# Ordering of the last hidden-pair ReLU against the Vector engine's maximum in the FP8 feed-forward phase

A Trainium2 kernel in raw Bass, reviewed for correctness before it was run.

## The reference

~~~python
import numpy as np
import jax
import jax.numpy as jnp
def _softmax(x, axis=-1):
    return jax.nn.softmax(x, axis=axis)
def _gelu(x):
    return jax.nn.gelu(x, approximate=True)
def _silu(x):
    return jax.nn.silu(x)
def _sigmoid(x):
    return jax.nn.sigmoid(x)
def _layernorm(x, axis=-1, eps=1e-05):
    m = jnp.mean(x, axis=axis, keepdims=True)
    v = jnp.var(x, axis=axis, keepdims=True)
    return (x - m) / jnp.sqrt(v + eps)
def _scatter_add(tgt, idx, src, axis=0):
    return tgt.at[idx].add(src)
def _segment_sum(src, seg, n):
    return jax.ops.segment_sum(src, seg, n)
kernel_name = 'mk_flamingo_gated_d2_seqx_r4_17af46'
def setup_inputs(seed: int=0):
    np.random.seed(seed)
    _w = jnp.asarray
    def _rec_inputs():
        import jax
        import jax.numpy as jnp
        _rk = jax.random.key(seed)
        x = -0.0002928 + 1 * jax.random.normal(jax.random.fold_in(_rk, 1), (8, 256, 512), jnp.float32)
        _lenS = 256 - jax.random.randint(jax.random.fold_in(_rk, 7), (8,), 0, max(1, 256 // 4) + 1, jnp.int32)
        _lenS2 = 256 - jax.random.randint(jax.random.fold_in(_rk, 8), (8,), 0, max(1, 256 // 4) + 1, jnp.int32)
        _ctx_2048P = jax.random.normal(jax.random.fold_in(_rk, 11), (8, 16, 512), jnp.float32)
        _ctx_2048c = jax.random.dirichlet(jax.random.fold_in(_rk, 511), 0.3 * jnp.ones((16,), jnp.float32), (8, 256))
        _ctx_2048t = jnp.einsum('bsk,bkd->bsd', _ctx_2048c, _ctx_2048P)
        _ctx_2048t = _ctx_2048t * jax.lax.rsqrt(jnp.mean(jnp.square(_ctx_2048t)) + 1e-12) * 0.953939
        ctx_2048 = -1.39393e-06 + 0.999914 * (_ctx_2048t + 0.3 * jax.random.normal(jax.random.fold_in(_rk, 611), (8, 256, 512), jnp.float32))
        fside_S2_0 = -0.00337071 + 1.01897 * jax.random.normal(jax.random.fold_in(_rk, 13), (256,), jnp.float32)
        _validS = jnp.arange(256)[None, :] < _lenS[:, None]
        _validS2 = jnp.arange(256)[None, :] < _lenS2[:, None]
        _causal = jnp.tril(jnp.ones((256, 256), dtype=bool))
        mask_Bx1x2048_fk1 = jnp.where(jnp.ones((8, 1, 512), dtype=bool), 1.0, 0.0).astype(jnp.float32)
        _g = jax.random.normal(jax.random.fold_in(_rk, 9001), (2, 2), jnp.float32)
        _g = jnp.sign(_g) * jnp.maximum(jnp.abs(_g), 1.0) + (_g == 0) * 1.0
        g_xattn = _g[0]
        g_ffn = _g[1]
        return (x, ctx_2048, fside_S2_0, mask_Bx1x2048_fk1, g_xattn, g_ffn)
    x, ctx_2048, fside_S2_0, mask_Bx1x2048_fk1, g_xattn, g_ffn = _rec_inputs()
    def _L0_xattn_setup():
        import math
        import jax, jax.numpy as jnp
        import numpy as np
        SIZE = 256
        HEADS = 16
        HEAD_DIM = SIZE // HEADS
        B, T, S = (2, 512, 512)
        NEG = 1000000.0
        key = jax.random.key(seed)
        ks = jax.random.split(key, 10)
        target = jax.random.normal(ks[0], (B, SIZE, T), dtype=jnp.float32)
        source = jax.random.normal(ks[1], (B, SIZE, S), dtype=jnp.float32)
        target_mask = (jax.random.uniform(ks[2], (B, 1, T)) > 0.1).astype(jnp.float32)
        source_mask = (jax.random.uniform(ks[3], (B, 1, S)) > 0.1).astype(jnp.float32)
        scale = 1.0 / math.sqrt(SIZE)
        Wq = jax.random.normal(ks[4], (SIZE, SIZE), dtype=jnp.float32) * scale
        Wk = jax.random.normal(ks[5], (SIZE, SIZE), dtype=jnp.float32) * scale
        Wv = jax.random.normal(ks[6], (SIZE, SIZE), dtype=jnp.float32) * scale
        bq = jax.random.normal(ks[7], (SIZE,), dtype=jnp.float32) * 0.01
        bk = jax.random.normal(ks[8], (SIZE,), dtype=jnp.float32) * 0.01
        bv = jax.random.normal(ks[9], (SIZE,), dtype=jnp.float32) * 0.01
        return {'target': target, 'source': source, 'target_mask': target_mask, 'source_mask': source_mask, 'Wq': Wq, 'bq': bq, 'Wk': Wk, 'bk': bk, 'Wv': Wv, 'bv': bv}
    _L0_xattn_all = _L0_xattn_setup()
    _L0_xattn_in = {k: v for k, v in _L0_xattn_all.items() if k in ('Wq', 'bq', 'Wk', 'bk', 'Wv', 'bv')}
    del _L0_xattn_all
    def _L0_ffn_setup():
        import jax, jax.numpy as jnp
        import numpy as np
        EPS = 1e-05
        def _quant_weight(w):
            scale = jnp.mean(jnp.abs(w)) + EPS
            wq = jnp.clip(jnp.round(w / scale), -1.0, 1.0) * scale
            return w + jax.lax.stop_gradient(wq - w)
        def _quant_act(x):
            scale = jnp.maximum(jnp.max(jnp.abs(x), axis=-1, keepdims=True), EPS) / 127.0
            xq = jnp.clip(jnp.round(x / scale), -128.0, 127.0) * scale
            return x + jax.lax.stop_gradient(xq - x)
        def bitlinear(x, w):
            return jnp.einsum('bsi,oi->bso', _quant_act(x), _quant_weight(w))
        key = jax.random.key(seed)
        k1, k2, k3, k4 = jax.random.split(key, 4)
        d_model, d_ff = (512, 2048)
        B, S = (4, 512)
        x = jax.random.normal(k1, (B, S, d_model), dtype=jnp.float32)
        w_gate = jax.random.normal(k2, (d_ff, d_model), dtype=jnp.float32) * 0.02
        w_up = jax.random.normal(k3, (d_ff, d_model), dtype=jnp.float32) * 0.02
        w_down = jax.random.normal(k4, (d_model, d_ff), dtype=jnp.float32) * 0.02
        return {'x': x, 'w_gate': w_gate, 'w_up': w_up, 'w_down': w_down}
    _L0_ffn_all = _L0_ffn_setup()
    _L0_ffn_in = {k: v for k, v in _L0_ffn_all.items() if k in ('w_gate', 'w_up', 'w_down')}
    del _L0_ffn_all
    def _L1_xattn_setup():
        import jax, jax.numpy as jnp
        import numpy as np
        key = jax.random.key(seed)
        ks = jax.random.split(key, 5)
        B, D, L, NH = (2, 256, 512, 8)
        H = D // NH
        return {'v': jax.random.normal(ks[0], (B, D, L), jnp.float32), 'k': jax.random.normal(ks[1], (H, L), jnp.float32) * 0.1, 'bias': jax.random.normal(ks[2], (D,), jnp.float32), 'x1': jax.random.normal(ks[3], (B, D, L), jnp.float32), 'x2': jax.random.normal(ks[4], (B, D, L), jnp.float32), 'num_heads': NH}
    _L1_xattn_all = _L1_xattn_setup()
    _L1_xattn_in = {k: v for k, v in _L1_xattn_all.items() if k in ('k',)}
    del _L1_xattn_all
    def _L1_ffn_setup():
        import jax, jax.numpy as jnp
        import numpy as np
        FP8_MAX = 448.0
        def _fp8_matmul(x2d, w):
            scale_x = jnp.maximum(jnp.max(jnp.abs(x2d)) / FP8_MAX, 1e-06)
            scale_w = jnp.maximum(jnp.max(jnp.abs(w)) / FP8_MAX, 1e-06)
            x8 = (x2d / scale_x).astype(jnp.float8_e4m3fn)
            w8 = (w / scale_w).astype(jnp.float8_e4m3fn)
            out = jnp.matmul(x8.astype(x2d.dtype), w8.astype(x2d.dtype).T)
            return out * (scale_x * scale_w)
        key = jax.random.key(seed)
        k1, k2, k3 = jax.random.split(key, 3)
        dim = 512
        B, S = (4, 512)
        x = jax.random.normal(k1, (B, S, dim), dtype=jnp.float32)
        std = 0.5 * dim ** (-0.5)
        w_fc = jax.random.normal(k2, (4 * dim, dim), dtype=jnp.float32) * std
        w_proj = jax.random.normal(k3, (dim, 4 * dim), dtype=jnp.float32) * std
        return {'x': x, 'w_fc': w_fc, 'w_proj': w_proj}
    _L1_ffn_all = _L1_ffn_setup()
    _L1_ffn_in = {k: v for k, v in _L1_ffn_all.items() if k in ('w_fc', 'w_proj')}
    del _L1_ffn_all
    return {'x': x, 'ctx_2048': ctx_2048, 'fside_S2_0': fside_S2_0, 'mask_Bx1x2048_fk1': mask_Bx1x2048_fk1, 'g_xattn': g_xattn, 'g_ffn': g_ffn, 'L0_xattn_Wq': _L0_xattn_in['Wq'], 'L0_xattn_bq': _L0_xattn_in['bq'], 'L0_xattn_Wk': _L0_xattn_in['Wk'], 'L0_xattn_bk': _L0_xattn_in['bk'], 'L0_xattn_Wv': _L0_xattn_in['Wv'], 'L0_xattn_bv': _L0_xattn_in['bv'], 'L0_ffn_w_gate': _L0_ffn_in['w_gate'], 'L0_ffn_w_up': _L0_ffn_in['w_up'], 'L0_ffn_w_down': _L0_ffn_in['w_down'], 'L1_xattn_k': _L1_xattn_in['k'], 'L1_ffn_w_fc': _L1_ffn_in['w_fc'], 'L1_ffn_w_proj': _L1_ffn_in['w_proj']}
def reference(x, ctx_2048, fside_S2_0, mask_Bx1x2048_fk1, g_xattn, g_ffn, L0_xattn_Wq, L0_xattn_bq, L0_xattn_Wk, L0_xattn_bk, L0_xattn_Wv, L0_xattn_bv, L0_ffn_w_gate, L0_ffn_w_up, L0_ffn_w_down, L1_xattn_k, L1_ffn_w_fc, L1_ffn_w_proj):
    import jax
    import jax.numpy as jnp
    def _L0_xattn_ref(target, source, target_mask, source_mask, Wq, bq, Wk, bk, Wv, bv):
        import math
        import jax, jax.numpy as jnp
        import numpy as np
        SIZE = 256
        HEADS = 16
        HEAD_DIM = SIZE // HEADS
        B, T, S = (2, 512, 512)
        NEG = 1000000.0
        b, _, t = target.shape
        s = source.shape[-1]
        q = jnp.einsum('oc,bct->bot', Wq, target) + bq[None, :, None]
        k = jnp.einsum('oc,bcs->bos', Wk, source) + bk[None, :, None]
        v = jnp.einsum('oc,bcs->bos', Wv, source) + bv[None, :, None]
        q = q.reshape(b, HEADS, HEAD_DIM, t)
        k = k.reshape(b, HEADS, HEAD_DIM, s)
        v = v.reshape(b, HEADS, HEAD_DIM, s)
        dot = jnp.einsum('bhdt,bhds->bhts', q, k) / math.sqrt(HEAD_DIM)
        mask = target_mask[:, :, :, None] * source_mask[:, :, None, :]
        dot = mask * dot - (1.0 - mask) * NEG
        amap = jax.nn.softmax(dot, axis=-1) * mask
        out = jnp.einsum('bhts,bhds->bhdt', amap, v)
        return out.reshape(b, HEADS * HEAD_DIM, t)
    def _L0_ffn_ref(x, w_gate, w_up, w_down):
        import jax, jax.numpy as jnp
        import numpy as np
        EPS = 1e-05
        def _quant_weight(w):
            scale = jnp.mean(jnp.abs(w)) + EPS
            wq = jnp.clip(jnp.round(w / scale), -1.0, 1.0) * scale
            return w + jax.lax.stop_gradient(wq - w)
        def _quant_act(x):
            scale = jnp.maximum(jnp.max(jnp.abs(x), axis=-1, keepdims=True), EPS) / 127.0
            xq = jnp.clip(jnp.round(x / scale), -128.0, 127.0) * scale
            return x + jax.lax.stop_gradient(xq - x)
        def bitlinear(x, w):
            return jnp.einsum('bsi,oi->bso', _quant_act(x), _quant_weight(w))
        gate = jax.nn.sigmoid(bitlinear(x, w_gate))
        up = bitlinear(x, w_up)
        h = gate * up
        return bitlinear(h, w_down)
    def _L1_xattn_ref(v, k, bias, x1, x2, num_heads):
        import jax, jax.numpy as jnp
        import numpy as np
        B, D, L = v.shape
        H = D // num_heads
        fft_size = 2 * L
        vr = v.reshape(B, H, num_heads, L)
        x1r = x1.reshape(B, H, num_heads, L)
        x2r = x2.reshape(B, H, num_heads, L)
        kv = vr[:, :, :, None, :] * x2r[:, :, None, :, :]
        k_f = jnp.fft.rfft(k.astype(jnp.float32), n=fft_size)
        y = jnp.fft.irfft(jnp.fft.rfft(kv, n=fft_size) * k_f[None, :, None, None, :], n=fft_size)[..., :L]
        skip = bias.astype(jnp.float32).reshape(H, num_heads)[None, :, :, None, None]
        y = y + kv * skip
        out = jnp.einsum('bhijl,bhil->bhjl', y, x1r)
        return out.reshape(B, D, L)
    def _L1_ffn_ref(x, w_fc, w_proj):
        import jax, jax.numpy as jnp
        import numpy as np
        FP8_MAX = 448.0
        def _fp8_matmul(x2d, w):
            scale_x = jnp.maximum(jnp.max(jnp.abs(x2d)) / FP8_MAX, 1e-06)
            scale_w = jnp.maximum(jnp.max(jnp.abs(w)) / FP8_MAX, 1e-06)
            x8 = (x2d / scale_x).astype(jnp.float8_e4m3fn)
            w8 = (w / scale_w).astype(jnp.float8_e4m3fn)
            out = jnp.matmul(x8.astype(x2d.dtype), w8.astype(x2d.dtype).T)
            return out * (scale_x * scale_w)
        shape = x.shape
        x2d = x.reshape(-1, shape[-1])
        h = _fp8_matmul(x2d, w_fc)
        h = jnp.square(jax.nn.relu(h))
        out = _fp8_matmul(h, w_proj)
        return out.reshape(*shape[:-1], -1)
    x = x + jnp.tanh(g_xattn[0]) * _L0_xattn_ref(_layernorm(x, axis=-1), ctx_2048, mask_Bx1x2048_fk1, mask_Bx1x2048_fk1, L0_xattn_Wq, L0_xattn_bq, L0_xattn_Wk, L0_xattn_bk, L0_xattn_Wv, L0_xattn_bv)
    x = x + jnp.tanh(g_ffn[0]) * _L0_ffn_ref(_layernorm(x, axis=-1), L0_ffn_w_gate, L0_ffn_w_up, L0_ffn_w_down)
    x = x + jnp.tanh(g_xattn[1]) * _L1_xattn_ref(_layernorm(x, axis=-1), L1_xattn_k, fside_S2_0, ctx_2048, ctx_2048, 8)
    x = x + jnp.tanh(g_ffn[1]) * _L1_ffn_ref(_layernorm(x, axis=-1), L1_ffn_w_fc, L1_ffn_w_proj)
    return x
_drawn_inputs = setup_inputs
def setup_inputs(seed=0):
    import zlib
    import numpy as np
    out = dict(_drawn_inputs(seed))
    spreads = {'g_ffn': (-1.0, 0.6)}
    factors = {'L0_xattn_bq': 64.0, 'L0_xattn_bk': 64.0, 'L0_xattn_bv': 39.736, 'L0_ffn_w_gate': 5.656}
    for name, (base, spread) in spreads.items():
        noise = np.random.default_rng([zlib.crc32(name.encode()), seed]).standard_normal(out[name].shape)
        drawn = base * np.exp(spread * noise) if base else spread * noise
        out[name] = jnp.asarray(drawn.astype(out[name].dtype))
    for name, factor in factors.items():
        out[name] = (out[name] * factor).astype(out[name].dtype)
    return out
~~~

## The kernel before

This version failed with a data race:

~~~text
PsumBankConflict: PSUM bank conflict (core 0): Activation READ(ps_fp8) and the earlier DVE READ(ps_fp8) both use PSUM bank 2, partitions 0-31, and nothing orders them: the earlier instruction is DVE instruction #1622 and engine Activation is only synchronized with DVE instructions through #1590. Two engines may not access one 2048-byte PSUM bank within the same 32-partition quadrant at the same time, reads included and whether or not their bytes overlap (here partitions 0-127 on DVE and 0-127 on Activation): the bank is one single-ported RAM per partition and the hardware does not arbitrate. On trn2 the NEFF runs to completion and NRT reports TRAINIUM_NC_ERROR_TYPE_PSUM_COLLISION (NRT_EXEC_COMPLETED_WITH_ERR, code 1004), a colliding read can return corrupted data and a colliding Activation or DVE write is mostly dropped; measured for every pairing of a PE write, an Activation read or write and a DVE read or write in one block, clean across quadrants and across banks. Order the two with a semaphore wait, or put them on different banks. (neuron-cc's scheduler fences such pairs, in a pass concourse does not run; Tile serializes the accesses to each PSUM bank.)
Prior Instruction I-8636 : DVE TensorReduce wait:S[z_done]>=32 out=[dt.float32@z_mx_set+31:[[32, 128], [1, 1]]] in=[dt.float32@ps_fp8_set+1024:[[4096, 128], [1, 1024]]] op=AluOpType.max axis=AxisListType.X  update:S[mx8_part]++1
[cut]
~~~

Parts that the change does not touch are left out, as marked.

~~~python
from contextlib import ExitStack
import concourse.bass as bass
from concourse import mybir
F32 = mybir.dt.float32
BF16 = mybir.dt.bfloat16
ALU = mybir.AluOpType
ACT = mybir.ActivationFunctionType
AX = mybir.AxisListType
P = 128
B = 8
C = 256
L = 512
CT = C // P
LT = L // P
ROWT = B * CT
HEADS, HD = 16, 16
UH = 8
NEG = 1.0e6
FF = 2048
MAGIC = 1.5 * 2.0 ** 23
QEPS = 1e-5
LN_EPS = 1e-5
Q_PART = (0, 0, 1, 1, 0, 2)
K_PART = (0, 1, 0, 1, 2, 0)
BLOCKS = len(Q_PART)
MASK_ROW = BLOCKS * HD
MAX_ROW = MASK_ROW + BLOCKS
EXTRA = BLOCKS + 2
# ... lines 29 to 36 left out
LN_STEPS = ROWT + 7
# ... lines 38 to 58 left out
def phase_setup(core, ctx, A):
    nc = core.nc
    with ExitStack() as free:
        def sb(name, shape, dt):
            return free.enter_context(nc.sbuf_tensor(name, shape, dt))
        def sem(name):
            return ctx.enter_context(nc.semaphore(name))
# ... lines 66 to 116 left out
def phase_project(core, ctx, A):
    nc, X = core.nc, core.X
    with ExitStack() as free:
        def sb(name, shape, dt):
            return free.enter_context(nc.sbuf_tensor(name, shape, dt))
        def sem(name):
            return ctx.enter_context(nc.semaphore(name))
# ... lines 124 to 141 left out
        ps = free.enter_context(nc.psum_tensor("ps_a", [P, 8, L], F32))
# ... lines 143 to 156 left out
        N = B // 2
# ... lines 158 to 353 left out
def phase_attention(core, ctx, A):
    nc, X = core.nc, core.X
    DW = UH * L // P
    with ExitStack() as free:
        def sb(name, shape, dt):
            return free.enter_context(nc.sbuf_tensor(name, shape, dt))
        def sem(name):
            return ctx.enter_context(nc.semaphore(name))
        Q = sb("q_stack", [P, 4, UH, L], BF16)
        K = sb("k_stack", [P, 4, UH, L], BF16)
        V = sb("v_all", [P, 2, LT, HEADS, HD + 1], F32)
# ... lines 365 to 374 left out
        S = free.enter_context(nc.psum_tensor("ps_s", [P, 4, L], F32))
        M = free.enter_context(nc.psum_tensor("ps_m", [P, 2, L], F32))
        O = free.enter_context(nc.psum_tensor("ps_o", [P, L], F32))
        R = free.enter_context(nc.psum_tensor("ps_r", [P, L], F32))
        RT = R[:].bitcast(BF16)
# ... lines 380 to 393 left out
        STEPS = 2 * LT
        TILES = UH * LT
        EACH = TILES // STEPS
        AHEAD = 2
        DEN_STEP, STATS_STEP = 2, 7
        TURN_STEP = STEPS - AHEAD
        LOADS = 16 * (2 * BLOCKS + 2)
# ... lines 401 to 684 left out
KT = FF // P
NCH = FF // L
FP8_MAX = 448.0
GROUP = 8
NGRP = C // GROUP
# ... lines 690 to 701 left out
def phase_bitlinear(core, ctx, A):
    nc, X = core.nc, core.X
    with ExitStack() as free:
        def sb(name, shape, dt):
            return free.enter_context(nc.sbuf_tensor(name, shape, dt))
        def sem(name):
            return ctx.enter_context(nc.semaphore(name))
# ... lines 709 to 717 left out
        G = free.enter_context(nc.psum_tensor("ps_g", [P, 2, 2, L], F32))
        XTP = free.enter_context(nc.psum_tensor("ps_xt", [P, 2 * L], BF16))
        HTP = free.enter_context(nc.psum_tensor("ps_ht", [P, 2, 2 * L], BF16))
        D = free.enter_context(nc.psum_tensor("ps_d", [P, L], F32))
# ... lines 722 to 935 left out
def phase_longconv(core, ctx, A):
    nc, X = core.nc, core.X
    with ExitStack() as free:
        def sb(name, shape, dt):
            return free.enter_context(nc.sbuf_tensor(name, shape, dt))
        def sem(name):
            return ctx.enter_context(nc.semaphore(name))
# ... lines 943 to 946 left out
        T = sb("toeplitz_sb", [P, 2, L], F32)
# ... lines 948 to 957 left out
        Y = free.enter_context(nc.psum_tensor("ps_y", [P, 2, LT, L], F32))
# ... lines 959 to 1026 left out
        ALL = [P, LT * B, GROUP, GROUP]
# ... lines 1028 to 1046 left out
                    nc.scalar.activation(w8a[:, par, :], w8f[:, par, :], ACT.Abs).then_inc(w8_abs, 1)
                over_tiles(act, NGRP, tile)
            @block.gpsimd
            def _(pool):
                def weights(g, par):
                    pool.wait_ge(w8_shifted, g + 1)
                    pool.wait_ge(w8_all, 1)
                    dst = core.w8[:, par].rearrange("p a b -> p (a b)")[:, bass.ds((L // 2) * (g - par), L)]
                    nc.gpsimd.tensor_tensor(dst, w8f[:, par, :], w8a[:, par, :], ALU.subtract).then_inc(w8_ready, 1)
                def tile(g, par, first, last):
                    if not early(g):
                        pool.wait_ge(y_done, g - 1)
                    pool.wait_ge(w8_all, 1)
                    nc.gpsimd.tensor_tensor(kv[:, par].rearrange("p l (b i j) -> p (l b) i j", b=B, i=GROUP),
                                            group(vT, g).unsqueeze(3).to_broadcast(ALL),
                                            group(cT, g).unsqueeze(2).to_broadcast(ALL), ALU.mult)\
                        .then_inc(kv_ready, 1)
                    if not first:
                        weights(g - 1, 1 - par)
                    if last:
                        weights(g, par)
                over_tiles(pool, NGRP, tile)
            @block.tensor
            def _(pe):
                def tile(g, par, first, last):
                    pe.wait_ge(T_loaded[par], 8 * (g - par) + 16)
                    if not early(g):
                        pe.wait_ge(z_ready, g - 1)
                    pe.wait_ge(kv_ready, g + 1)
                    for lt in range(LT):
                        for m in range(lt + 1):
                            mm = nc.tensor.matmul(Y[:, par, lt, :], T[:, par, (lt - m) * P:(lt - m + 1) * P],
                                                  kv[:, par, m, :], start=(m == 0), stop=(m == lt))
                    mm.then_inc(y_done, 1)
                over_tiles(pe, NGRP, tile)
            @block.vector
            def _(dve):
                def tile(g, par, first, last):
                    if not first:
                        dve.wait_ge(gain_ready, g)
                    nc.vector.tensor_tensor(gate[:, 0], group(vT, g), group(cT, g), ALU.mult).then_inc(gate_ready, 1)
                    dve.wait_ge(w8_abs, g + 1)
                    nc.vector.tensor_scalar(w8a[:, par, :], w8a[:, par, :], w8s[:, R20, par:par + 1], FLOOR8,
                                            ALU.mult, ALU.max).then_inc(w8_anchored, 1)
                    dve.wait_ge(gate_ready, g + 1)
                    bias_i = biasr[:, bass.ds(GROUP * g, GROUP)].unsqueeze(1).to_broadcast([P, LT * B, GROUP])
                    if not first:
                        dve.wait_ge(skip_ready, g)
                    nc.vector.tensor_tensor(gate[:, 1], gate[:, 0], bias_i, ALU.mult).then_inc(gain_ready, 1)
                    dve.wait_ge(w8_anchored, g + 1)
                    nc.vector.scalar_tensor_tensor(w8f[:, par, :], w8f[:, par, :], w8s[:, RC, par:par + 1],
                                                   w8a[:, par, :], ALU.mult, ALU.add).then_inc(w8_shifted, 1)
                    dve.wait_ge(gain_ready, g + 1)
                    if not first:
                        dve.wait_ge(skipj_ready, g)
                    nc.vector.tensor_reduce(skip[:], gate[:, 1], AX.X, ALU.add).then_inc(skip_ready, 1)
                    dve.wait_ge(y_done, g + 1)
                    if not first:
                        dve.wait_ge(red_ready, g)
                    nc.vector.tensor_tensor(z[:], Y[:, par].rearrange("p l (b i j) -> p (l b) i j", b=B, i=GROUP),
                                            group(cT, g).unsqueeze(3).to_broadcast(ALL), ALU.mult).then_inc(z_ready, 1)
                    dve.wait_ge(skip_ready, g + 1)
                    if not first:
                        dve.wait_ge(o_ready, g)
                    nc.vector.tensor_tensor(skip_j[:], group(cT, g),
                                            skip[:].unsqueeze(2).to_broadcast([P, LT * B, GROUP]), ALU.mult)\
                        .then_inc(skipj_ready, 1)
                    dve.wait_ge(z_ready, g + 1)
                    nc.vector.tensor_reduce(red[:], z[:].rearrange("p n i j -> p n j i"), AX.X, ALU.add)\
                        .then_inc(red_ready, 1)
                    dve.wait_ge(red_ready, g + 1)
                    dve.wait_ge(skipj_ready, g + 1)
                    nc.vector.tensor_tensor(group(vT, g), red[:], skip_j[:], ALU.add).then_inc(o_ready, 1)
                over_tiles(dve, NGRP, tile)
        with nc.Block() as block:
            @block.tensor
            def _(pe):
                def tile(t, par, first, last):
                    if not early(t):
                        pe.wait_ge(xl_updated, t - 1)
                    pe.wait_ge(o_copied, t + 1)
                    for lt in range(LT):
                        mm = nc.tensor.transpose(Y[:, par, 0, lt * P:(lt + 1) * P], kv[:, par, 0, lt * P:(lt + 1) * P],
                                                 core.ident[:])
                    mm.then_inc(o_turned, 1)
                over_tiles(pe, ROWT, tile)
            @block.scalar
            def _(act):
                def tile(t, par, first, last):
                    if not early(t):
                        act.wait_ge(o_turned, t - 1)
                    act.wait_ge(w8_all, 1)
                    src = vT[:].rearrange("p l b (ct c) -> p l (b ct) c", ct=CT)[:, :, bass.ds(t, 1), :]
                    nc.scalar.activation(kv[:, par, 0:1].rearrange("p a (l c) -> p l a c", l=LT), src, ACT.Copy)\
                        .then_inc(o_copied, 1)
                over_tiles(act, ROWT, tile)
            @block.vector
            def _(dve):
                def tile(t, par, first, last):
                    dve.wait_ge(o_turned, t + 1)
                    xt = X[:, bass.ds(t, 1), :]
                    nc.vector.scalar_tensor_tensor(xt, Y[:, par, 0:1, :], core.tanh_g[:, 1:2], xt, ALU.mult, ALU.add)\
                        .then_inc(xl_updated, 1)
                    if not first:
                        statistics(t - 1)
                    if last:
                        statistics(t)
                def statistics(t):
                    dve.wait_ge(xl_updated, t + 1)
                    dve.wait_ge(w8_all, 1)
                    row_stats(core, t)
                over_tiles(dve, ROWT, tile)
TWO20 = 2.0 ** 20
FLOOR8 = 1.5 * 2.0 ** 14
SCALE_MIN = 1e-6
RING = 4
H_RING = 8
def phase_fp8_layer(core, ctx, A, out):
    nc, X = core.nc, core.X
    NRC = ROWT // 4
    XP = ROWT // 2
    HT = NRC * KT
    NP = HT // 2
    PER = KT // 2
    NZ = HT - 2
    FR = 3
    with ExitStack() as free:
        def sb(name, shape, dt):
            return free.enter_context(nc.sbuf_tensor(name, shape, dt))
        def sem(name):
            return ctx.enter_context(nc.semaphore(name))
        z = sb("hidden", [P, NZ, L], F32)
        mx = sb("z_mx", [P, NP], F32)
        nb = sb("x_shift", [P, ROWT], F32)
        s = sb("s8", [P, 16], F32)
        MX, MA, SX, RX, RX20, C1, ZM, ZA, KS, KI, K10, HM, HS, Z1, CO = range(15)
        def col(c):
            return s[:, c:c + 1]
        spare = core.w3[:, 2]
        x8T = spare
        y_anchor = spare[:, 0:2].bitcast(F32)
        h8 = spare[:, 2:4].rearrange("p a (b l) -> p (a b) l", b=2)
        z_tail = spare[:, 3:4].bitcast(F32).rearrange("p a l -> p (a l)")
        XN, XV, XA, X8 = NZ - ROWT, NZ - ROWT - 4, NZ - ROWT - 8, NZ - ROWT - 10
        xn = z[:, XN:NZ]
        x8 = z[:, X8:X8 + 2, :].bitcast(BF16)
        PS = free.enter_context(nc.psum_tensor("ps_fp8", [P, 8, L], F32))
        TP = PS[:, 6:8, :].bitcast(BF16)
        D = PS[:, 4:8, :]
        fc = core.w8[:, 0]
        proj = core.w8[:, 1].rearrange("p a b -> p (a b)").rearrange("p (k o) -> p k o", k=KT)
        s_step, nb_ready, xn_ready, mx_part, mx_ready, all_ready = (sem(n) for n in (
            "s8_step", "x8_nb", "xn8_ready", "mx8_part", "mx8_ready", "mx8_all"))
        split, summed, x8_ready, x8_turned, x8T_ready = (sem(n) for n in (
            "e8_split", "e8_sum", "x8_ready", "x8_turned", "x8T_ready"))
        z_done, relu_done, h8_ready, h8_used = (sem(n) for n in ("z_done", "relu_done", "h8_ready", "h8_used"))
        d_taken, x_final, x_last, out_stored = (sem(n) for n in ("d8_taken", "x_final", "x_last", "out_stored"))
        X_SCALES, Y_SCALES, OUT_SCALE = 4, 7, 11
        def xv(p):
            return z[:, XV + 2 * (p % 2):XV + 2 * (p % 2) + 2, :]
        def xa(p):
            return z[:, XA + 2 * (p % 2):XA + 2 * (p % 2) + 2, :]
        def F(q):
            return PS[:, 2 * (q % FR):2 * (q % FR) + 2, :]
        def flat(v):
            return v.rearrange("p a l -> p (a l)")
        def pair_of(j):
            c, i = (j // PER - 1) % NRC, j % PER
            return PER * c + ((i - 1) % PER if c == NRC - 1 else i)
        def hidden(q):
            return flat(z[:, 2 * q:2 * q + 2, :]) if q < NP - 1 else z_tail
        def yv(j):
            return flat(PS[:, 2 * (j % 2):2 * (j % 2) + 2, :])
        def rows_of(c):
            return (c - 1) % NRC
        with nc.Block() as block:
            @block.scalar
            def _(act):
                ln_scalar(core, act, 3)
                act.wait_ge(nb_ready, 1)
                for t in range(ROWT):
                    nc.scalar.activation(xn[:, t, :], X[:, t, :], ACT.Identity, bias=nb[:, t:t + 1],
                                         scale=core.rstd[:, t:t + 1]).then_inc(xn_ready, 1)
                def split_x(p):
                    if p == 0:
                        act.wait_ge(s_step, X_SCALES)
                    if p >= 2:
                        act.wait_ge(x8_ready, p - 1)
                    src = xn[:, 2 * p:2 * p + 2, :]
                    nc.scalar.activation(xv(p), src, ACT.Copy, scale=col(RX))
                    nc.scalar.activation(xa(p), src, ACT.Abs, scale=col(RX20)).then_inc(split, 1)
                def place_x8(p):
                    act.wait_ge(x8_turned, p + 1)
                    dst = x8T.rearrange("p l (t r) -> p t l r", r=P)[:, 2 * p:2 * p + 2]
                    nc.scalar.activation(dst, TP[:, p % 2, :].rearrange("p (t l r) -> p t l r", t=2, l=LT), ACT.Copy)\
                        .then_inc(x8T_ready, 1)
                def relu(q):
                    act.wait_ge(z_done, q + 1)
                    if q == X8 // 2:
                        act.wait_ge(x8_turned, XP)
                    nc.scalar.activation(hidden(q), flat(F(q)), ACT.Relu, scale=col(C1)).then_inc(relu_done, 1)
                split_x(0)
                split_x(1)
                place_x8(0)
                for p in range(2, XP):
                    split_x(p)
                    if p >= 3:
                        relu(p - 3)
                    place_x8(p - 1)
                relu(XP - 3)
                place_x8(XP - 1)
                for q in range(XP - 2, NP):
                    relu(q)
                def split_y(j):
                    if j == 0:
                        act.wait_ge(s_step, Y_SCALES)
                    if j >= 2:
                        act.wait_ge(h8_ready, j - 1)
                    src = hidden(pair_of(j))
                    nc.scalar.activation(yv(j), src, ACT.Square, scale=col(KI))
                    nc.scalar.activation(y_anchor[:, j % 2], src, ACT.Square, scale=col(K10)).then_inc(split, 1)
                def take_out(c, r):
                    act.wait_ge(h8_used, PER * (c + 1))
                    if c == 0 and r == 0:
                        act.wait_ge(s_step, OUT_SCALE)
                    nc.scalar.activation(z[:, HT - KT + 4 * c + r, :], D[:, r, :], ACT.Identity, scale=col(CO))\
                        .then_inc(d_taken, 1)
                for j in range(NP):
                    split_y(j)
                    if j > PER and j % PER in (1, 2):
                        for r in range(2):
                            take_out(j // PER - 1, 2 * (j % PER - 1) + r)
            @block.gpsimd
            def _(pool):
                pool.wait_ge(mx_ready, 1)
                nc.gpsimd.partition_all_reduce(col(MA), col(MX), P, bass.bass_isa.ReduceOp.max).then_inc(all_ready, 1)
                pool.wait_ge(mx_ready, 2)
                nc.gpsimd.partition_all_reduce(col(ZA), col(ZM), P, bass.bass_isa.ReduceOp.max).then_inc(all_ready, 1)
                for c in range(NRC - 1):
                    for r in range(4):
                        xt = X[:, 4 * rows_of(c) + r, :]
                        pool.wait_ge(d_taken, 4 * c + r + 1)
                        nc.gpsimd.tensor_tensor(xt, xt, z[:, HT - KT + 4 * c + r, :], ALU.add).then_inc(x_final, 1)
            @block.tensor
            def _(pe):
                def turn_x8(p):
                    pe.wait_ge(x8_ready, p + 1)
                    if p >= 2:
                        pe.wait_ge(x8T_ready, p - 1)
                    for t in range(2):
                        for lt in range(LT):
                            c = LT * t + lt
                            mm = nc.tensor.transpose(TP[:, p % 2, c * P:(c + 1) * P],
                                                     x8[:, p % 2, c * P:(c + 1) * P], core.ident16[:])
                    mm.then_inc(x8_turned, 1)
                def expand(q):
                    if q % PER == 0:
                        pe.wait_ge(x8T_ready, 2 * (q // PER + 1))
                    if q >= FR:
                        pe.wait_ge(relu_done, q - FR + 1)
                    rc = q // PER
                    for i in range(2):
                        ot = 2 * (q % PER) + i
                        for k in range(LT):
                            mm = nc.tensor.matmul(F(q)[:, i, :], fc[:, k, ot * P:(ot + 1) * P],
                                                  x8T[:, k, L * rc:L * (rc + 1)], start=(k == 0), stop=(k == LT - 1))
                    mm.then_inc(z_done, 1)
                turn_x8(0)
                turn_x8(1)
                for q in range(NP):
                    expand(q)
                    if q + 2 < XP:
                        turn_x8(q + 2)
                def contract(j):
                    c, i, q = j // PER, j % PER, pair_of(j)
                    pe.wait_ge(h8_ready, j + 1)
                    if j == 0:
                        pe.wait_ge(relu_done, NP)
                    for t in range(2):
                        ot = 2 * (q % PER) + t
                        for r in range(4):
                            if c and i == 0 and t == 0:
                                pe.wait_ge(d_taken, 4 * (c - 1) + r + 1)
                            mm = nc.tensor.matmul(D[:, r, :], h8[:, j % 4, L * t + r * P:L * t + (r + 1) * P],
                                                  proj[:, ot, :], start=(i == 0 and t == 0),
                                                  stop=(i == PER - 1 and t == 1))
                    mm.then_inc(h8_used, 1)
                for j in range(NP):
                    contract(j)
            @block.vector
            def _(dve):
                n = [0]
                def step(ins):
                    ins.then_inc(s_step, 1)
                    n[0] += 1
                    dve.wait_ge(s_step, n[0])
                ln_vector(core, dve, 3)
                nc.vector.scalar_tensor_tensor(nb[:], core.mean[:], -1.0, core.rstd[:], ALU.mult, ALU.mult)\
                    .then_inc(nb_ready, 1)
                for p in range(XP):
                    dve.wait_ge(xn_ready, 2 * p + 2)
                    nc.vector.tensor_reduce(mx[:, p:p + 1], xn[:, 2 * p:2 * p + 2, :], AX.XY, ALU.max,
                                            apply_absolute_value=True).then_inc(mx_part, 1)
                dve.wait_ge(mx_part, XP)
                nc.vector.tensor_reduce(col(MX), mx[:, 0:XP], AX.X, ALU.max).then_inc(mx_ready, 1)
                dve.wait_ge(all_ready, 1)
                step(nc.vector.tensor_scalar(col(SX), col(MA), 1.0 / FP8_MAX, SCALE_MIN, ALU.mult, ALU.max))
                step(nc.vector.reciprocal(col(RX), col(SX)))
                step(nc.vector.tensor_scalar(col(RX20), col(RX), TWO20, None, ALU.mult))
                step(nc.vector.tensor_tensor(col(C1), col(SX), core.w8_scale[:, 0:1], ALU.mult))
                for p in range(XP):
                    dve.wait_ge(split, p + 1)
                    nc.vector.scalar_tensor_tensor(xv(p), xa(p), FLOOR8, xv(p), ALU.max, ALU.add).then_inc(summed, 1)
                    dve.wait_ge(summed, p + 1)
                    if p >= 2:
                        dve.wait_ge(x8_turned, p - 1)
                    nc.vector.scalar_tensor_tensor(x8[:, p % 2, :], flat(xa(p)), FLOOR8, flat(xv(p)), ALU.max,
                                                   ALU.subtract, reverse1=True).then_inc(x8_ready, 1)
                for q in range(NP - 1):
                    dve.wait_ge(relu_done, q + 1)
                    nc.vector.tensor_reduce(mx[:, q:q + 1], hidden(q), AX.X, ALU.max).then_inc(mx_part, 1)
                dve.wait_ge(z_done, NP)
                last = mx[:, NP - 1:NP]
                nc.vector.tensor_reduce(last, flat(F(NP - 1)), AX.X, ALU.max).then_inc(mx_part, 1)
                dve.wait_ge(mx_part, XP + NP)
                nc.vector.tensor_scalar(last, last, col(C1), None, ALU.mult).then_inc(mx_part, 1)
                dve.wait_ge(mx_part, XP + NP + 1)
                nc.vector.tensor_reduce(col(ZM), mx[:], AX.X, ALU.max).then_inc(mx_ready, 1)
                dve.wait_ge(all_ready, 2)
                step(nc.vector.tensor_scalar(col(KS), col(ZA), FP8_MAX ** -0.5, SCALE_MIN ** 0.5, ALU.mult, ALU.max))
                step(nc.vector.reciprocal(col(KI), col(KS)))
                step(nc.vector.tensor_scalar(col(K10), col(KI), TWO20 ** 0.5, None, ALU.mult))
                step(nc.vector.tensor_tensor(col(HM), col(ZA), col(ZA), ALU.mult))
                step(nc.vector.tensor_scalar(col(HS), col(HM), 1.0 / FP8_MAX, SCALE_MIN, ALU.mult, ALU.max))
                step(nc.vector.tensor_tensor(col(Z1), col(HS), core.w8_scale[:, 1:2], ALU.mult))
                step(nc.vector.tensor_tensor(col(CO), col(Z1), core.tanh_g[:, 3:4], ALU.mult))
                for j in range(NP):
                    dve.wait_ge(split, XP + j + 1)
                    nc.vector.scalar_tensor_tensor(yv(j), y_anchor[:, j % 2], FLOOR8, yv(j), ALU.max, ALU.add)\
                        .then_inc(summed, 1)
                    dve.wait_ge(summed, XP + j + 1)
                    if j >= 4:
                        dve.wait_ge(h8_used, j - 3)
                    nc.vector.scalar_tensor_tensor(h8[:, j % 4, :], y_anchor[:, j % 2], FLOOR8, yv(j), ALU.max,
                                                   ALU.subtract, reverse1=True).then_inc(h8_ready, 1)
                dve.wait_ge(h8_used, NP)
                for r in range(4):
                    xt = X[:, 4 * rows_of(NRC - 1) + r, :]
                    nc.vector.scalar_tensor_tensor(xt, D[:, r, :], col(CO), xt, ALU.mult, ALU.add).then_inc(x_last, 1)
            @block.sync
            def _(sp):
                for c in range(NRC):
                    for r in range(4):
                        t = 4 * rows_of(c) + r
                        if c < NRC - 1:
                            sp.wait_ge(x_final, 4 * c + r + 1)
                        else:
                            sp.wait_ge(x_last, r + 1)
                        sp.dma_start(out[t // CT, (t % CT) * P:(t % CT + 1) * P], X[:, t, :]).then_inc(out_stored, 16)
                sp.wait_ge(out_stored, 16 * ROWT)
def build(nc, A, out):
    core = Core()
    core.nc = nc
    core.q_parts = nc.dram_tensor("q_parts", (B, 3, C, L), BF16, kind="Internal").ap()
    core.k_parts = nc.dram_tensor("k_parts", (B, 3, C, L), BF16, kind="Internal").ap()
    core.v_rows = nc.dram_tensor("v_rows", (B, P, LT * HEADS * (HD + 1)), F32, kind="Internal").ap()
    core.den_rows = nc.dram_tensor("den_rows", (2, UH, L), F32, kind="Internal").ap()
    core.inv_rows = nc.dram_tensor("inv_rows", (2, UH, L), F32, kind="Internal").ap()
    core.mask_q = nc.dram_tensor("mask_q", (B, EXTRA, L), BF16, kind="Internal").ap()
    core.mask_k = nc.dram_tensor("mask_k", (B, EXTRA, L), BF16, kind="Internal").ap()
    with ExitStack() as ctx:
        def sb(name, shape, dt):
            return ctx.enter_context(nc.sbuf_tensor(name, shape, dt))
        core.X = sb("X", [P, ROWT, L], F32)
        core.mean = sb("mean", [P, ROWT], F32)
        core.rstd = sb("rstd", [P, ROWT], F32)
        core.gates = sb("gates", [P, 4], F32)
        core.tanh_g = sb("tanh_g", [P, 4], F32)
        core.ident = sb("ident_sb", [P, P], F32)
        core.ident16 = sb("ident16", [P, P], BF16)
        columns = sb("columns", [P, 16], F32)
        core.warm, core.magic, core.down_gain = columns[:, 0:1], columns[:, 1:2], columns[:, 2:3]
        core.w_scale, core.w_recip = columns[:, 3:6], columns[:, 6:9]
        core.w8_scale, core.w8_max = columns[:, 9:11], columns[:, 11:13]
        core.bn = sb("bn", [P, ROWT, 6], F32)
        core.ln_tmp = sb("ln_tmp", [P, 4, ROWT], F32)
        core.stats_step, core.var_ready, core.std_ready = (ctx.enter_context(nc.semaphore(n)) for n in (
            "stats_step", "var_ready", "std_ready"))
        phase_setup(core, ctx, A)
        phase_project(core, ctx, A)
        core.w3 = sb("w3", [P, 3, 4, FF], BF16)
        core.w8 = core.w3[:, 0:2]
        phase_attention(core, ctx, A)
        phase_bitlinear(core, ctx, A)
        phase_longconv(core, ctx, A)
        phase_fp8_layer(core, ctx, A, out)
def kernel(**inputs):
    import numpy as np
    import concourse.bacc as bacc
    from concourse.bass_utils import run_bass_kernel_spmd
    def arr(name):
# ... lines 1448 to 1470 left out
    A = {n: nc.dram_tensor("in_" + n, a.shape, mybir.dt.from_np(a.dtype), kind="ExternalInput").ap()
         for n, a in arrays.items()}
    out = nc.dram_tensor("out", (B, C, L), F32, kind="ExternalOutput").ap()
# ... lines 1474 to 1477 left out
~~~

## The change

In `phase_fp8_layer` the Vector engine takes the maximum of the last hidden pair straight from PSUM, while the Scalar engine applies ReLU to the same pair and writes it to `z_tail`. The change makes the Scalar engine wait until that maximum has been read before it reads the same banks. It reuses the existing counter `mx_part`, so no new semaphore is needed and the two engines no longer share a bank at the same time.

~~~diff
--- before.py
+++ after.py
@@ -1243,8 +1243,10 @@
                 def relu(q):
                     act.wait_ge(z_done, q + 1)
                     if q == X8 // 2:
                         act.wait_ge(x8_turned, XP)
+                    if q == NP - 1:
+                        act.wait_ge(mx_part, XP + NP)
                     nc.scalar.activation(hidden(q), flat(F(q)), ACT.Relu, scale=col(C1)).then_inc(relu_done, 1)
                 split_x(0)
                 split_x(1)
                 place_x8(0)
~~~

## The check

The check is the build for the chip, then a run in the instruction-level simulator with its race detector on. The run must end, and the outputs must be finite and agree with the reference within bounds. The ways it can end:

A. it passes
B. a data race: two accesses to the same memory (SBUF, PSUM or DRAM) that nothing orders, a PSUM bank conflict among them
C. a semaphore race: a wait that different increments can meet, or an increment or clear that is not ordered with a wait and can change what the wait sees
D. deadlock or hang: instructions wait on each other for ever, whether the build finds the cycle, the simulator stops, or the run times out
E. NaN or inf turns up in an output or on the way
F. wrong values: finite, but they differ from the reference by more than the check allows
G. a read of memory that was never written or still holds another tile's data, or an access out of bounds
H. the build refuses the kernel: no space, an operand or instruction that the hardware rules do not allow, or a check of the builder such as low-precision accumulation
I. the chip stops the program with an error

## The review, before the run

The sizes are NP = 32, XP = 8, PER = 8, NRC = 4, FR = 3, NZ = 62 and HT = 64.

**The reported conflict.** `F(31)` is banks 2-3, since 31 % 3 = 1. Before the last reduce, `mx_part` receives 8 increments from the x loop and 31 from `for q in range(NP - 1)`. The reduce of `flat(F(NP - 1))` makes the 40th. `act.wait_ge(mx_part, XP + NP)` waits for 40, so relu(31) starts after that read. Every increment comes from the Vector engine in order, and the later 41st cannot satisfy the wait early. This closes the bank conflict.

**Deadlock.** The 40th increment needs `relu_done` 31, given by relu(30), which precedes relu(31) on the Scalar engine. It also needs `z_done` 32, and expand(31) needs only `relu_done` 29. There is no cycle.

**PSUM afterwards.**
- `yv(0)` is banks 0-1, last read by relu(30). `yv(1)` is banks 2-3, whose Vector read is now ordered.
- split_y(j) for j >= 2 waits for `h8_ready` j-1, so the Vector engine has finished with that half.
- `D` is banks 4-7. contract(0) waits for `relu_done` 32, and each later first matmul waits for its own `d_taken`.
- The final Vector read of `D` waits for `h8_used` 32.

**SBUF reuse.**
- `take_out` writes z[48..59], which held hidden(24..29). Those were read at j = 1..6 and the writes start at j = 9.
- `h8[:, 2]` and `h8[:, 3]` overlay `z_tail`. `z_tail` is read at j = 0, and the Vector writes at j = 2 and 3 wait for `split`.
- `y_anchor` and `z_tail` overlay `x8T`, which the PE has finished reading once `z_done` is 32.

**The doubtful place: `z_tail` on the Scalar engine itself.** `pair_of(0)` gives c = 3 and (0-1) % 8 = 7, so it returns 31. split_y(0) therefore reads `hidden(31)`, which is `z_tail`. relu(31) is the immediately preceding Scalar compute instruction, and it writes `z_tail`.

The only wait between them is `act.wait_ge(s_step, Y_SCALES)`, for 7. The Vector chain behind that value waits for `relu_done` only up to 31 (q = 30). It then takes the last pair through `dve.wait_ge(z_done, NP)` and PSUM, then `mx_part`, `mx_ready` and `all_ready`. None of these depends on relu(31) completing. The new wait sits before relu(31), so it adds nothing after it. No wait for `relu_done` 32 exists on the Scalar engine; only the PE has one, in contract(0).

This is a read-after-write on one pipelined engine with no completion semaphore. The Trainium skill (VectorE: DVE Perf Modes) says program order does not make such a read safe, and reports stale reads for a ScalarE result as well. The kernel follows that rule elsewhere: `dve.wait_ge(summed, p + 1)` stands between two dependent Vector instructions, and `step` waits after each one. The other hidden pairs are covered, because the Vector engine waited for their `relu_done` before it advanced `s_step`.

In simulated time the all-reduce probably leaves relu(31) long finished, so the values would be right. A detector that follows semaphore order would still report an Activation write and Activation read of `w3`. The remaining doubt is whether it checks same-engine reads on the Scalar engine. The visible Scalar code has no comparable uncovered case that already ran.

**Numerics.** Since C1 > 0, max(F)·C1 agrees with the maximum after ReLU; a negative value loses to the other columns, which are >= 0. K10 is 1024·KI exactly, so the anchor is exactly 2^20 times the value. FLOOR8 has ulp 2^-9, the e4m3 subnormal step.

**Build.** The previous version built and ran to relu(31); one extra wait changes no operand.

The least trusted place is the transition from relu(31) to split_y(0) through `z_tail`.

A 0.30, B 0.61, C 0.02, D 0.02, E 0.01, F 0.02, G 0.01, H 0.005, I 0.005

Forecast: B

## The result

The version failed with a data race.

~~~text
RaceCondition: Single-core race (core 0)
READ(w3) without proper synchronization with prior op WRITE(w3) which is Activation instruction #693, but this READ is only synchronized with Activation instructions through #692.
Prior Instruction I-7668 : ACT Activation wait:S[mx8_part]>=40 out=[dt.float32@w3_set+11264:[[12288, 128], [1, 1024]]] in=[dt.float32@ps_fp8_set+1024:[[4096, 128], [1, 1024]], 0, dt.float32@s8_set+5:[[16, 128], [1, 1]], 0] func=ActivationFunctionType.Relu  update:S[relu_done]++1
Current Instruction I-7670 : ACT Activation wait:S[s8_step]>=7 out=[dt.float32@ps_fp8_set:[[4096, 128], [1, 1024]]] in=[dt.float32@w3_set+11264:[[12288, 128], [1, 1024]], 0, dt.float32@s8_set+9:[[16, 128], [1, 1]], 0] func=ActivationFunctionType.Square 
~~~

## The repair

A later version passed the same check. Against the failing version:

~~~diff
--- before.py
+++ after.py
@@ -1256,18 +1256,19 @@
                         relu(p - 3)
                     place_x8(p - 1)
                 relu(XP - 3)
                 place_x8(XP - 1)
                 for q in range(XP - 2, NP):
                     relu(q)
                 def split_y(j):
                     if j == 0:
                         act.wait_ge(s_step, Y_SCALES)
+                        act.wait_ge(relu_done, NP)
                     if j >= 2:
                         act.wait_ge(h8_ready, j - 1)
                     src = hidden(pair_of(j))
                     nc.scalar.activation(yv(j), src, ACT.Square, scale=col(KI))
                     nc.scalar.activation(y_anchor[:, j % 2], src, ACT.Square, scale=col(K10)).then_inc(split, 1)
                 def take_out(c, r):
                     act.wait_ge(h8_used, PER * (c + 1))
                     if c == 0 and r == 0:
                         act.wait_ge(s_step, OUT_SCALE)
~~~

## Why

**The lines.** `relu(31)` is the last trip of `for q in range(XP - 2, NP)`. It writes `hidden(31)`, which is `z_tail` because q = NP - 1. The next activation in code order is the first one in `split_y(0)`. It reads `hidden(pair_of(0))`. With `PER` = 8 and `NRC` = 4, `pair_of(0)` has c = (0 - 1) % 4 = 3 and i = 0, and returns 8·3 + (0 - 1) % 8 = 31. So the Scalar engine reads `z_tail` straight after writing it.

**The message fits this pair.**
- `w3` holds 24576 BF16 per partition, or 12288 float32. `spare` is `core.w3[:, 2]` and starts at float32 element 8192. `z_tail` is `spare[:, 3:4]`, another 3072 on, so it starts at 11264. Both instructions name `w3_set+11264` with 1024 elements.
- The prior one waits on `mx8_part` >= 40, which among the Scalar instructions only the ReLU of q = NP - 1 does (XP + NP = 8 + 32). It reads `ps_fp8_set+1024`, bank 2, the start of `F(31)`.
- The current one waits on `s8_step` >= 7 (`Y_SCALES`), scales by column 9 (`KI`) and writes `ps_fp8_set`, which is `yv(0)`.

**Why only "through #692".** The one wait between the write and the read is `act.wait_ge(s_step, Y_SCALES)`. Step 7 follows `all_ready` 2, `mx_ready` 2 and 41 increments of `mx_part`. In that chain the Vector engine waited for `relu_done` only up to 31, in `for q in range(NP - 1)`, so it proves completion up to `relu(30)`. The last pair bypasses `z_tail`: its maximum comes from `flat(F(NP - 1))` after `z_done`. Nothing on the path to step 7 depends on `relu(31)`, the prior instruction, #693. `relu(30)` is the activation before it, which agrees with #692.

**The tested change.** `act.wait_ge(mx_part, XP + NP)` orders the Vector read of `F(31)` before `relu(31)`. It answers the earlier bank conflict: this run gets past `relu(31)`, and the line stays in the passing version. It stands before the write, so it says nothing about the write's completion. By the code, this order was already missing in the version before, whose run stopped at the bank conflict. That the earlier version would have failed here too is not run.

**The repair.** `act.wait_ge(relu_done, NP)` at j == 0 makes the Scalar engine wait for its own completions. `relu` is called for q = 0..4 beside `split_x`, for 5, then for 6..31. That is 32 calls with one increment each, and nothing else raises `relu_done`. A value of 32 therefore means `relu(31)` has completed. The wait cannot deadlock, because all 32 calls come earlier in the same stream and `relu(31)` needs only `z_done` 32 and `mx_part` 40, neither of which waits for `split_y`.

This is a cure: it puts a completion between write and read, and it covers the second `Square` of `split_y(0)` as well. The `s_step` wait is still needed for `KI` and `K10`. The wait for `relu_done` in `contract(0)` has no bearing on this, since it holds the PE and not the Scalar engine.

The passing run settles that this one wait was enough for the check. It does not show whether any value was ever wrong without it.

## On a chip

The hazard is real by rule: the Trainium skill's page "VectorE: DVE Perf Modes" measures stale reads between consecutive instructions of one engine without a semaphore, though on the Scalar engine only for an accumulator output used as the next `scale`, not for a tile such as this one. Here the way to `s_step` 7 also passes through several Vector instructions and a GpSimd all-reduce after `mx_part` 40, so `relu(31)` may usually have finished in time. Nothing shown measures that, and nothing guarantees it.

## The review in hindsight

The review named the fault, the buffer and the letter. The deciding step was evaluating `pair_of(0)` to 31, which makes `split_y(0)` read what the preceding activation wrote. It then followed the `s_step` chain back and found that it waits for `relu_done` "only up to 31 (q = 30)". The tool's "only synchronized with Activation instructions through #692" says the same.

It was also right that the new wait "sits before relu(31), so it adds nothing after it", and that only the PE waits for `relu_done` 32. The 0.30 left for A rested on whether the detector checks same-engine reads on the Scalar engine; the result shows that it does. The remark that simulated time probably leaves `relu(31)` finished was a guess, rightly kept apart from the ordering argument.

A small omission: it does not say outright that the same gap was already in the version before the change.

## What to carry to other kernels

When one race has been fixed with a new wait, trace the same data on to its next reader, because the run that failed stopped before reaching it. A wait placed before a write says nothing about that write's completion. A read on the same engine needs a wait on the writer's own completion, direct or through a chain that really includes it, or an explicit drain between the two. Where one trip of a loop takes a shortcut, as the last maximum does here by reading PSUM, check which orderings the ordinary trips gave for free and this one lost.
